# A change to a kernel

A Trainium2 kernel in raw Bass. Each change is traced through the code before it is run; then its result is given, and at the end why.

## The inputs

The reference program's inputs, by name, type and shape:

~~~text
L0_attn_a_x: float32 [4, 1024, 128]
L0_attn_a_cantor_coords: float32 [256]
L0_attn_a_Wq: float32 [128, 128]
L0_attn_a_Wk: float32 [128, 128]
L0_attn_a_Wv: float32 [128, 128]
L0_attn_a_Wo: float32 [128, 128]
L0_attn_a_bo: float32 [128]
L0_attn_b_Wq: float32 [128, 128]
L0_attn_b_bq: float32 [128]
L0_attn_b_Wk: float32 [128, 128]
L0_attn_b_bk: float32 [128]
L0_attn_b_Wv: float32 [128, 128]
L0_attn_b_bv: float32 [128]
L0_attn_b_Wo: float32 [128, 128]
L0_attn_b_bo: float32 [128]
L0_ffn_gate_w: float32 [128, 8]
L0_ffn_w1: float32 [8, 128, 512]
L0_ffn_w2: float32 [8, 512, 128]
~~~

## The kernel

This version passes the check below. Parts that the changes do not touch are left out, as marked.

~~~python
from contextlib import ExitStack
import numpy as np
import concourse.bass as bass
from concourse import mybir
F32 = mybir.dt.float32
BF16 = mybir.dt.bfloat16
U16 = mybir.dt.uint16
U32 = mybir.dt.uint32
I32 = mybir.dt.int32
ALU = mybir.AluOpType
ACT = mybir.ActivationFunctionType
AX_X = mybir.AxisListType.X
P = 128
B, S, C = 4, 1024, 128
H, D = 16, 8
J, G = 4, 4
ROWS = P // J
TB = S // P
TT = B * TB
QB = 64
NBLK = S // QB
# ... lines 22 to 24 left out
KEYS_A = 2 * QB
QH = 32
KEYS_H = QH + WIN
NG = 8
KEYS_B = QB + NG
EXT_B = NBLK * KEYS_B
GLOBALS = [int(v) for v in np.linspace(0, S - 1, NG).astype(np.int64)]
E, F = 8, 512
FC = F // P
# ... lines 34 to 39 stand in the diff
assert ST % LOT == 0
LOTS = ST // LOT
HB = NBLK // 2
HKEYS = 576
# ... lines 44 to 52 left out
RING = 3
# ... lines 54 to 59 left out
    return (np.ascontiguousarray(a, dtype=np.float32).view(np.uint32) >> 16).astype(np.uint16)
def constants():
# ... lines 62 to 79 left out
    stack = np.zeros((P, G), np.float32)
    stack[np.arange(P), (np.arange(P) // D) % G] = 1
    sums = np.broadcast_to(np.repeat(np.eye(G), D, axis=1).reshape(1, G * ROWS), (P, G * ROWS))
# ... lines 83 to 90 stand in the diff
class Signal:
    def __init__(self, ctx, nc, name, events, by=1):
        self.sem = ctx.enter_context(nc.semaphore(name))
# ... lines 94 to 98 left out
        self.engine, self.reached = engine, {}
    def wait_ge(self, signal, value):
        if self.reached.get(signal, 0) < value:
            self.engine.wait_ge(signal.sem, value)
            self.reached[signal] = value
def order(step):
# ... lines 105 to 107 left out
    def route(l, u):
        stages = []
        for b in range(u * B // U, (u + 1) * B // U):
            stages += [*(("moments", "f", l, b, h) for h in range(2)), *(("norm", "f", l, b, h) for h in range(4))]
        for c in range(UT // 4):
            stages += [("fturn", l, u, c), ("gates", l, u, c), ("tops", l, u, c)]
# ... lines 114 to 119 stand in the diff
        first, second = PAIRS[ring[0] % 3], PAIRS[(ring[0] + 1) % 3]
        ring[0] += 2
        return (*first, *second)
    def attention(l):
        n_tiles = B * TB
        beside = {}
# ... lines 126 to 169 left out
        for c, (p, slot) in enumerate((((11, "V"), (12, "V"), (18, "V"), (19, "V")),
                                       ((11, "M"), (12, "M"), (19, "M"), (20, "M")))[l]):
# ... lines 172 to 205 left out
        assert not beside
    def experts(l, early, late):
        step("load", l, 0, 0, None)
# ... lines 209 to 215 stand in the diff
                while done[i] < len(stages) and done[i] < len(stages) * (m - 1 - start) / within:
                    step(*stages[done[i]], (6, 7))
                    done[i] += 1
            if m < n_tiles:
                step("own_w1", *at(m), None)
# ... lines 221 to 232 stand in the diff
    experts(0, [*route(0, 1), ("scatter", 0, 1, 0, UT)], combine(0, 0) + prepare(1, 0))
    attention(1)
    experts(1, [*route(1, 1), ("scatter", 1, 1, 0, UT)], combine(1, 0))
    for stage in combine(1, 1):
# ... lines 237 to 240 left out
    if kind in ("keys", "queries", "values_in", "output", "gscore"):
        return [5]
    if kind in ("score", "exps"):
# ... lines 244 to 248 left out
    if kind in ("gquery", "fturn", "fold", "gturn", "gout"):
# ... lines 250 to 262 left out
def build(nc, x_in, w_a, bo_a, w_b, bo_b, b_cols_in, gate_w, w1, w2, masks_in, shifts_in, table_in, out):
    with ExitStack() as ctx:
        def sb(name, shape, dt=F32):
            return ctx.enter_context(nc.sbuf_tensor(name, shape, dt))
# ... lines 267 to 276 left out
        on = sb("on", [P, DEEP, P])
# ... lines 278 to 281 left out
        b_nat = sb("b_nat", [P, 2, C])
        b_cols = sb("b_cols", [P, 3])
        gate = sb("gate", [P, E])
# ... lines 285 to 291 stand in the diff
        veps = sb("veps", [P, TB])
        rstd = sb("rstd", [P, TB])
        shift = sb("shift", [P, TB])
        gq = sb("gq", [P, NG])
        gbd = sb("gbd", [P, H, NG])
        gp = sb("gp", [P, S])
        gs = sb("gs", [P, 4])
        turned = sb("turned", [P, NBLK * P])
        gpT = turned[:].rearrange("p (n q) -> p n q", q=P)
# ... lines 301 to 307 stand in the diff
        topi = sb("topi", [P, UT, 8], U32)
        topf = sb("topf", [P, UT, TOP])
# ... lines 310 to 312 left out
        wtop = sb("wtop", [P, U, TOP, UT, 1])
        hot = sb("hot", [P, TOP, UT, E])
        both = sb("both", [P, UT, E])
        whole = sb("whole", [P, UT, E])
        upto = sb("upto", [P, UT, E])
        rank = sb("rank", [P, UT, E])
        ones = sb("ones", [P, P])
        n_int = sb("n_int", [P, 2, E], U32)
# ... lines 321 to 341 stand in the diff
        shift_rows = (masks[:, 3 * P:4 * P], 2), (masks[:, 4 * P:5 * P], 2 + NG + 1)
        eye = table[:, 0:P]
# ... lines 344 to 353 stand in the diff
                           [list(whole_vz.ap[0]), [VZ, n * J], [ROWS, G], [1, D]])
        def vz_strip(part, blk, j):
            return bass.AP(vz[:].tensor, ((part * HB + blk) * J + j) * VZ, [list(vz[:].ap[0]), [ROWS, G], [1, D]])
        own_head = head_of.rearrange("p (h o) -> p h o", o=1).broadcast_to([P, H, NG])
        w1_flat = w1_sb[:].rearrange("c e f -> c (e f)")
        w2_flat = w2_sb[:].rearrange("f e k c -> f (e k c)")
# ... lines 360 to 370 stand in the diff
            return u * ST + n
        def tile_at(m):
            return m // ST, m % ST
# ... lines 374 to 378 left out
        stages, nth, fills, riding = [], {}, [0] * 8, set()
        def note(kind, *rest):
            key, bks = rest[:-1], rest[-1]
# ... lines 382 to 390 left out
        def fill(kind, *key, j=0):
            return nth[kind, key, j]
# ... lines 393 to 399 left out
        def events(kind):
            return [s[1:] for s in stages if s[0] == kind]
        def signal(name, its_events, by=1):
            return Signal(ctx, nc, name, its_events, by)
        full = [signal(f"full{i}", range(fills[i])) for i in range(8)]
        free = [signal(f"free{i}", range(fills[i])) for i in range(8)]
# ... lines 406 to 408 left out
        got_bo = [signal(f"got_bo{l}", [0], 16) for l in range(2)]
        got_w1, got_w2 = signal("got_w1", [0], 16), signal("got_w2", [0], 16)
# ... lines 411 to 417 stand in the diff
        centred = signal("centred", [key[:-1] for key in events("norm") if key[-1] == 0])
        normed = signal("normed", [(*key[:-1], t) for key in events("norm") for t in range(2 * key[-1], 2 * key[-1] + 2)])
        norms = [key[:-1] for key in events("norm") if key[-1] == 0]
# ... lines 421 to 435 left out
        ridden = signal("ridden", [s for s in stages if (s[0], s[1:]) in riding])
        routing = signal("routing", [(*key, what) for key in events("weigh") for what in ROUTING])
        wexp_done = signal("wexp_done", events("weigh"))
# ... lines 439 to 451 stand in the diff
                if kind in parts:
                    parts[kind](*rest)
            return step
# ... lines 455 to 476 left out
        def group_before(l, b, u, back=1):
# ... lines 478 to 483 left out
        def sync_program(engine):
            sp = Engine(engine)
            nc.sync.dma_start(x[:, 0:TB, :], x_dram[0]).then_inc(got_x[0].sem, 16)
            nc.sync.dma_start(table[:], table_in).then_inc(got_table.sem, 16)
# ... lines 488 to 493 left out
            def rows(l, b, u, bks):
                sp.wait_ge(negated, negated[l, b, u, "low"])
                sp.wait_ge(got_shifts, 16)
                before = attention_before(l, b)
                if before:
                    e_bk, e_n = fill("exps", *before, u * TG + TG - 1, j=J - 1)
                    sp.wait_ge(full[e_bk], e_n + 1)
                columns = slice(u * TG * BANK, (u + 1) * TG * BANK)
                for part in range(2):
                    strips = shifts[part:P:ROWS, columns].rearrange("j (r n) -> j r n", n=P)
                    for i in range(P // ROWS):
                        nc.sync.dma_start(strips[:, :, i * ROWS:(i + 1) * ROWS],
                                          neg[i * ROWS:i * ROWS + 4 * J, u % 2, part, :]).then_inc(row_in[u % 2].sem, 16)
            def load(l, u, lot, bks):
# ... lines 508 to 522 stand in the diff
                bk, nf = fill("second", l, u, n)
                sp.wait_ge(free[bk], nf + 1)
                if l:
                    for t in range(UT - 4, UT):
# ... lines 527 to 532 stand in the diff
                at = u * UT + t
# ... lines 534 to 540 stand in the diff
            mm, transpose = nc.tensor.matmul, nc.tensor.transpose
            def turn(l, b, c, bks):
                bk, n = fill("turn", l, b, c)
# ... lines 544 to 549 left out
            def keys(l, b, h, i, bks):
                bk, n = fill("keys", l, b, h, i)
                at, width = h * (S // 2, HKEYS)[l] + 512 * i, (512, HKEYS - 512)[i]
# ... lines 553 to 557 left out
            def queries(l, b, h, bks):
# ... lines 559 to 562 left out
            def score(l, b, t, bks):
# ... lines 564 to 577 left out
                for h in range(4):
                    blk = 2 * t + h // 2
                    part, cols = keys_of(l, blk)
                    first = cols.start + (QH * (h % 2) if l == 0 else 0)
# ... lines 582 to 587 left out
            def values_in(l, b, h, c, bks):
                n_keys, step = (KEYS_A, KEYS_B)[l], (QB, KEYS_B)[l]
# ... lines 590 to 597 left out
            def exps(l, b, t, bks):
                u = t // TG
                shift, n_rows = shift_rows[l]
# ... lines 601 to 616 left out
                for h in range(2):
                    blk = 2 * t + h
                    part, first = keys_of(l, blk)[0], keys_of(l, blk)[1].start
# ... lines 620 to 664 left out
            def fold(l, bks):
# ... lines 666 to 669 left out
                mm(bank[bk][:, 0:C], rden[:], w_attn[1][:, 3, :], start=True, stop=True).then_inc(full[bk].sem, 1)
# ... lines 671 to 688 left out
            def gturn(l, b, c, bks):
# ... lines 690 to 711 left out
            def fturn(l, u, c, bks):
                bk, n = fill("fturn", l, u, c)
# ... lines 714 to 720 stand in the diff
                ride, at = rides("gates", l, u, c)
                t_bk, t_n = fill("fturn", l, u, c)
# ... lines 723 to 730 left out
            def count(l, u, bks):
# ... lines 732 to 735 left out
                for j, counter in enumerate((ones[:], before)):
                    bk, n = fill("count", l, u, j=j)
                    first = at + (j * UT * E if ride else 0)
# ... lines 739 to 743 left out
            def xturn(l, u, n, bks):
                lot, r = n // LOT, (u * LOTS + n // LOT) % 2
# ... lines 746 to 752 stand in the diff
                second_weights[l, u, n] = nc.tensor.value_load(owner[0:1, u, n:n + 1], min_val=0, max_val=(E - 1) * F)
                m = nth_tile(u, n)
                bk, nf = fill("first", l, u, n)
# ... lines 756 to 758 left out
                pe.wait_ge(free[bk], nf)
# ... lines 760 to 763 left out
            def second(l, u, n, bks):
                weights = w2_flat[:, bass.DynSlice(second_weights.pop((l, u, n)), F)]
                bk, nf = fill("second", l, u, n)
                h_bk, h_n = fill("first", l, u, n)
                pe.wait_ge(free[h_bk], h_n + 1)
                pe.wait_ge(got_w2, 16)
                pe.wait_ge(free[bk], nf)
                for k in range(FC):
                    ins = mm(bank[bk][:, 0:C], hidT[:, nth_tile(u, n) % 2, k * P:(k + 1) * P], weights[:, k * C:(k + 1) * C],
                             start=k == 0, stop=k == FC - 1)
                ins.then_inc(full[bk].sem, 1)
# ... lines 775 to 779 left out
        def vector_program(engine):
            dve = Engine(engine)
            copy, ts, tt = nc.vector.tensor_copy, nc.vector.tensor_scalar, nc.vector.tensor_tensor
            stt, scan = nc.vector.scalar_tensor_tensor, nc.vector.tensor_tensor_scan
            nc.vector.memset(ones[:], 1.0).then_inc(made.sem, 1)
# ... lines 785 to 790 stand in the diff
                dve.wait_ge(*x_ready(l, b, h, site == "f"))
                tiles = range(4 * h, 4 * h + 4)
# ... lines 793 to 799 left out
                if h:
                    dve.wait_ge(measured, measured[site, l, b, h, "agg"])
                    ts(veps[:], mv[:, :, 1], EPS, None, ALU.add).then_inc(measured.sem, 1)
            def norm(site, l, b, h, bks):
# ... lines 804 to 809 left out
                stt(out=shift[:], in0=mv[:, :, 0], scalar=-1.0, in1=rstd[:], op0=ALU.mult, op1=ALU.mult).then_inc(
                    centred.sem, 1)
            def edges(l, b, bks):
# ... lines 813 to 815 left out
                if l == 0:
                    ends = ext[:, b % 2, :]
                    copy(ends[:, 0:PAD], ends[:, PAD:PAD + 1].broadcast_to([P, PAD]))
                    copy(ends[:, PAD + S:EXT_A], ends[:, PAD + S - 1:PAD + S].broadcast_to([P, PAD])).then_inc(edged.sem, 1)
# ... lines 820 to 825 left out
            def keys(l, b, h, i, bks):
                bk, n = fill("keys", l, b, h, i)
                width = (512, HKEYS - 512)[i]
# ... lines 829 to 834 left out
                ts(kk[:, h, 512 * i:512 * i + width], bank[bk][:, 0:width], b_cols[:, 1:2] if l else no_bias, None,
                   ALU.add).then_inc(free[bk].sem, 1)
            def score(l, b, t, bks):
                u = t // TG
                if group_before(l, b, u, 2):
                    dve.wait_ge(negated, negated[(*group_before(l, b, u, 2), "turned")])
# ... lines 841 to 843 left out
            def maxima(l, b, t, strips):
                n_keys, u = (KEYS_H, KEYS_B)[l], t // TG
                for j in strips:
                    bk, n = fill("score", l, b, t, j=j)
                    dve.wait_ge(full[bk], n + 1)
                    nc.vector.reduce_max(mx[:, u % 2, 4 * j:4 * j + 4],
                                         bank[bk][:, 0:4 * n_keys].rearrange("p (h k) -> p h k", h=4),
                                         AX_X).then_inc(free[bk].sem, 1)
            def rows(l, b, u, bks):
# ... lines 853 to 861 left out
                dve.wait_ge(negated, negated[l, b, u, "turned"])
                ts(neg[:, u % 2, 0, :], turned_mx[:, u % 2, :], -1.0, None, ALU.mult).then_inc(negated.sem, 1)
# ... lines 864 to 866 left out
            def sums(l, b, t, bks):
# ... lines 868 to 878 left out
                tt(on[:, t, :], bank[bk][:, 0:P], rden[:], ALU.mult).then_inc(free[bk].sem, 1)
# ... lines 880 to 903 left out
            def gquery_(l, b, bks):
# ... lines 905 to 914 left out
                tt(gbd[:], gq[:].rearrange("p (o n) -> p o n", o=1).broadcast_to([P, H, NG]), own_head,
                   ALU.mult).then_inc(gquery.sem, 1)
            def gmax_(l, b, bks):
                bk, n = fill("gscore", l, b, 1)
                dve.wait_ge(free[bk], n + 1)
                nc.vector.reduce_max(gs[:, 0:1], gp[:], AX_X).then_inc(gmax.sem, 1)
                dve.wait_ge(gmax, gmax[l, b, "max"])
                ts(gs[:, 1:2], gs[:, 0:1], -SCALE, None, ALU.mult).then_inc(gmax.sem, 1)
# ... lines 923 to 925 left out
            def gout_(l, b, bks):
# ... lines 927 to 931 left out
                stt(out=gsel[:], in0=bank[bk][:, 0:ROWS].rearrange("p (g d) -> p g d", g=G), scalar=gs[:, 3:4],
                    in1=own_group, op0=ALU.mult, op1=ALU.mult).then_inc(free[bk].sem, 1)
# ... lines 934 to 936 left out
                dve.wait_ge(gout_done, gout_done[l, b, "turned"])
                nc.vector.reduce_sum(gout[:, b % 2, :], gselT[:].rearrange("p g n -> p n g"), AX_X).then_inc(gout_done.sem, 1)
            def gates(l, u, c, bks):
# ... lines 940 to 943 left out
                copy(logits[:, 4 * c:4 * c + 4, :], bank[bk][:, at:at + 4 * E].rearrange("p (t n) -> p t n", t=4)).then_inc(
# ... lines 945 to 954 left out
            def weigh(l, u, bks):
                dve.wait_ge(topped, topped[l, u, UT // 4 - 1, "topi"])
                copy(topf[:], topi[:, :, 0:TOP]).then_inc(routing.sem, 1)
                tt(wdif[:], top[:, :, 1:2], top[:, :, 0:1], ALU.subtract).then_inc(routing.sem, 1)
# ... lines 959 to 964 left out
                tt(both[:], hot[:, 0], hot[:, 1], ALU.add).then_inc(routing.sem, 1)
            def weights(l, u, bks):
                dve.wait_ge(wexp_done, wexp_done[l, u])
                ts(wsum[:], wexp[:], 1.0, None, ALU.add).then_inc(routing.sem, 1)
                dve.wait_ge(routing, routing[l, u, "wsum"])
                nc.vector.reciprocal(wtop[:, u, 0], wsum[:]).then_inc(routing.sem, 1)
                dve.wait_ge(routing, routing[l, u, "wtop0"])
                tt(wtop[:, u, 1], wexp[:], wtop[:, u, 0], ALU.mult).then_inc(routing.sem, 1)
            def count(l, u, bks):
                ride, at = rides("count", l, u)
                for j, counts in enumerate((whole, rank)):
                    bk, n = fill("count", l, u, j=j)
                    first = at + (j * UT * E if ride else 0)
# ... lines 978 to 983 left out
            def tiles(l, u, bks):
# ... lines 985 to 989 left out
                tt(rank[:], rank[:], upto[:], ALU.add).then_inc(routing.sem, 1)
                dve.wait_ge(routing, routing[l, u, "rank1"])
                tt(rank[:], rank[:], whole[:], ALU.subtract).then_inc(routing.sem, 1)
                ts(n_int[:, 0], upto[:, UT - 1, :], P - 1.0, None, ALU.add).then_inc(routing.sem, 1)
                dve.wait_ge(routing, routing[l, u, "tiles1"])
                ts(n_int[:, 1], n_int[:, 0], P.bit_length() - 1, None, ALU.logical_shift_right).then_inc(routing.sem, 1)
                dve.wait_ge(routing, routing[l, u, "tiles2"])
                copy(n_flt[:, 0], n_int[:, 1]).then_inc(routing.sem, 1)
                dve.wait_ge(routing, routing[l, u, "tiles3"])
                scan(n_flt[:, 1], ones[:, 0:E], n_flt[:, 0], 0.0, ALU.mult, ALU.add).then_inc(routing.sem, 1)
                dve.wait_ge(routing, routing[l, u, "tiles4"])
                tt(n_flt[:, 2], n_flt[:, 1], n_flt[:, 0], ALU.subtract).then_inc(routing.sem, 1)
                dve.wait_ge(routing, routing[l, u, "tiles5"])
                stt(out=rank[:], in0=n_flt[:, 2:3, :].broadcast_to([P, UT, E]), scalar=float(P), in1=rank[:],
                    op0=ALU.mult, op1=ALU.add).then_inc(routing.sem, 1)
            def slots(l, u, bks):
                dve.wait_ge(routing, routing[l, u, "rank3"])
                for i in range(TOP):
                    if i:
                        dve.wait_ge(routing, routing[l, u, f"slot{i - 1}"])
                    tt(hit[:], hot[:, i], rank[:], ALU.mult).then_inc(routing.sem, 1)
                    dve.wait_ge(routing, routing[l, u, f"own{i}"])
                    nc.vector.reduce_sum(slot_f[:, i, :], hit[:], AX_X).then_inc(routing.sem, 1)
                dve.wait_ge(routing, routing[l, u, f"slot{TOP - 1}"])
                if l:
# ... lines 1015 to 1020 stand in the diff
                dve.wait_ge(routing, routing[l, u, "owner1"])
                nc.vector.reduce_sum(owner_f[:, 0, :], passed[:], AX_X).then_inc(routing.sem, 1)
                dve.wait_ge(routing, routing[l, u, "owner2"])
                ts(owner_f[:, 1, :], owner_f[:, 0, :], E - 1.0, float(F), ALU.min, ALU.mult).then_inc(routing.sem, 1)
# ... lines 1025 to 1028 left out
                copy(owner[:, u, :], owner_f[:, 1, :]).then_inc(routing.sem, 1)
            def own_w1(l, u, n, bks):
# ... lines 1031 to 1033 left out
                if m < AHEAD:
                    dve.wait_ge(*values_read(l, B - 1, TB - 1))
                else:
                    bk, nf = fill("first", l, *tile_at(m - AHEAD))
                    dve.wait_ge(full[bk], nf + 1)
                offset = nc.vector.value_load(owner[0:1, u, n:n + 1], min_val=0, max_val=(E - 1) * F)
                copy(w1_own[:, m % AHEAD, :], w1_flat[:, bass.DynSlice(offset, F)]).then_inc(w1_in.sem, 1)
            def second(l, u, n, bks):
                bk, nf = fill("second", l, u, n)
                dve.wait_ge(full[bk], nf + 1)
# ... lines 1044 to 1051 stand in the diff
                for i in range(TOP):
                    if i:
                        dve.wait_ge(added, added[l, u, t, i - 1])
                    stt(out=x[:, at, :], in0=got[:, t % 4, i, :], scalar=wtop[:, u, i, t], in1=x[:, at, :],
                        op0=ALU.mult, op1=ALU.add).then_inc(added.sem, 1)
            order(every({
                "moments": moments, "norm": norm, "edges": edges, "keys": keys, "score": score, "score2": score2, "rows": rows,
# ... lines 1059 to 1065 stand in the diff
            nc.scalar.dma_start(b_nat[:, 0, :], bo_a.broadcast_to([P, C])).then_inc(got_bo[0].sem, 16)
            nc.scalar.dma_start(gate[:], gate_w).then_inc(got_gate.sem, 16)
            nc.scalar.dma_start(w1_sb[:], w1.rearrange("e c f -> c e f")).then_inc(got_w1.sem, 16)
            nc.scalar.dma_start(w2_sb[:], w2.rearrange("e (k f) c -> f e k c", f=P)).then_inc(got_w2.sem, 16)
            nc.scalar.dma_start(w_attn[1][:], w_b.rearrange("m c e -> c m e")).then_inc(got_w[1].sem, 16)
            nc.scalar.dma_start(b_nat[:, 1, :], bo_b.broadcast_to([P, C])).then_inc(got_bo[1].sem, 16)
# ... lines 1072 to 1079 stand in the diff
                first = 0
                if site == "a":
                    to = xn
# ... lines 1083 to 1086 left out
                else:
                    to, first = fxn, b * TB % UT
                    u = b * TB // UT
                    if (l, u) != (0, 0):
# ... lines 1091 to 1097 stand in the diff
                act.wait_ge(full[bk], n + 1)
                before = (l, b - 2) if b > 1 else (l - 1, B - 2 + b) if l else None
# ... lines 1100 to 1103 left out
                copy(ext_body(l, b, c), bank[bk][:].rearrange("p (n q) -> p n q", q=QB)).then_inc(free[bk].sem, 1)
            def queries(l, b, h, bks):
# ... lines 1106 to 1112 left out
                activation(q_nat[:], bank[bk][:], ACT.Identity, bias=b_cols[:, 0:1] if l else no_bias).then_inc(free[bk].sem, 1)
            def values_in(l, b, h, c, bks):
# ... lines 1115 to 1118 left out
                if at >= RING:
                    was = at - RING
                    act.wait_ge(*values_read(was // 2 // B, was // 2 % B, was % 2 * 4 + 3))
                copy(vz_data(n_keys, at % RING, 4 * c, 4),
                     bank[bk][0:n_keys, :].rearrange("p (n g d) -> p n g d", g=G, d=D)).then_inc(free[bk].sem, 1)
# ... lines 1124 to 1131 left out
            def gscore(l, b, h, bks):
# ... lines 1133 to 1138 left out
                copy(gp[:, 512 * h:512 * h + 512], bank[bk][:]).then_inc(free[bk].sem, 1)
            def gmax_(l, b, bks):
                act.wait_ge(gmax, gmax[l, b, "shift"])
# ... lines 1142 to 1144 left out
                activation(gp[:], gp[:], ACT.Exp, bias=gs[:, 1:2], scale=SCALE, accum_out=gs[:, 2:3]).then_inc(gexp.sem, 1)
            def gturn(l, b, c, bks):
# ... lines 1147 to 1153 stand in the diff
                bk, n = fill("fturn", l, u, c)
                act.wait_ge(full[bk], n + 1)
                before = (l, u, c - 1) if c else (l, u - 1, UT // 4 - 1) if u else (l - 1, U - 1, UT // 4 - 1)
# ... lines 1157 to 1159 left out
                copy(gT[:], bank[bk][:]).then_inc(free[bk].sem, 1)
# ... lines 1161 to 1163 left out
            def xturn(l, u, n, bks):
                m = nth_tile(u, n)
                bk, nf = fill("xturn", l, u, n)
                act.wait_ge(full[bk], nf + 1)
                if m >= 2:
                    f_bk, f_n = fill("first", l, *tile_at(m - 2))
                    act.wait_ge(full[f_bk], f_n + 1)
                copy(xsT[:, m % 2, :], bank[bk][:, 0:P]).then_inc(free[bk].sem, 1)
            def first(l, u, n, bks):
                m = nth_tile(u, n)
                bk, nf = fill("first", l, u, n)
                act.wait_ge(full[bk], nf + 1)
                if m >= 2:
                    s_bk, s_n = fill("second", l, *tile_at(m - 2))
# ... lines 1178 to 1182 left out
        def gpsimd_program(engine):
            pool = Engine(engine)
            nc.gpsimd.memset(vz[:].rearrange("p r n j c -> p (r n j c)"), 0.0).then_inc(blank.sem, 1)
            def moments(site, l, b, h, bks):
# ... lines 1187 to 1194 left out
            def queries(l, b, h, bks):
# ... lines 1196 to 1206 left out
            def bias(l, b, bks):
# ... lines 1208 to 1212 left out
                nc.gpsimd.tensor_tensor(x[:, b * TB:(b + 1) * TB, :], x[:, b * TB:(b + 1) * TB, :],
                                        b_nat[:, l:l + 1, :].broadcast_to([P, TB, C]), ALU.add).then_inc(biased.sem, 1)
# ... lines 1215 to 1221 stand in the diff
                        pool.wait_ge(loaded[r], loaded[r][0, u, lot])
# ... lines 1223 to 1230 stand in the diff
                    pool.wait_ge(stored[r], stored[r][l, u, lot])
                if t >= 4:
                    pool.wait_ge(added, added[l, u, t - 4, TOP - 1])
                elif (l, u) != (0, 0):
                    l0, u0 = (l, u - 1) if u else (l - 1, U - 1)
                    pool.wait_ge(added, added[l0, u0, UT - 4 + t, TOP - 1])
                for i in range(TOP):
                    nc.gpsimd.indirect_dma_start(
                        got[:, t % 4, i, :], None, ys_dram[u],
                        bass.IndirectOffsetOnAxis(slot[:, u, i, t:t + 1], 0)).then_inc(fetched[t % 4].sem, 16)
# ... lines 1241 to 1247 stand in the diff
        block.scalar(scalar_program)
        block.gpsimd(gpsimd_program)
def kernel(**inputs):
# ... lines 1251 to 1255 left out
    masks, shifts, table = constants()
# ... lines 1257 to 1278 left out
        args.append(nc.dram_tensor(name, arr.shape, mybir.dt.from_np(arr.dtype), kind="ExternalInput").ap())
# ... lines 1280 to 1282 left out
~~~

## The check

Each version is built for the chip and then run in the instruction-level simulator with its race detector on. The run must end, and the outputs must be finite and agree with the reference within bounds. A version can fail by a data race, a semaphore race, a deadlock, NaN or inf, wrong values, a read of memory that it has not written, or a refusal by the build. The simulator fills memory that was never written with NaN and refuses most reads of bytes that still belong to an earlier tile.

## Change 1, to the kernel above

~~~diff
--- before.py
+++ after.py
@@ -34,6 +34,7 @@
 U = 2
 UT = TT // U
 TOP = 2
+CW = C + 3 * TOP
 ST = UT * TOP + E - 1
 LOT = 3
 AHEAD = 3
@@ -83,8 +84,11 @@
     before = (np.arange(P)[:, None] < np.arange(P)[None, :]).astype(np.float32)
     slot_tiles = np.tile(np.arange(ST, dtype=np.float32), (P, 1))
     experts = np.tile(np.arange(E, dtype=np.float32), (P, 1))
+    p = np.arange(P, dtype=np.float32)[:, None]
+    own_slots = P * np.arange(ST, dtype=np.float32) + p + 1
+    returns = (P * (1 + np.arange(UT))[:, None] + P * UT * np.arange(TOP)).reshape(1, UT * TOP) + p
     table = np.concatenate([np.eye(P, dtype=np.float32), cols, heads, stack, experts, sums, before,
-                            slot_tiles], axis=1)
+                            slot_tiles, own_slots, returns, p], axis=1)
     return bf16_bits(masks), bf16_bits(shifts.reshape(P, -1)), np.ascontiguousarray(table.astype(np.float32))
 PAIRS = ((0, 1), (2, 3), (6, 7))
 RIDE = "ride"
@@ -114,6 +118,8 @@
         return [*stages, ("weigh", l, u), ("count", l, u), ("weights", l, u), ("tiles", l, u), ("slots", l, u),
                 ("owners", l, u)]
     def combine(l, u):
+        if (l, u) == (1, 1):
+            return [("back", l, u, q) for q in range(UT // 4)] + [("join", l, u, 4 * q + 3) for q in range(UT // 4)]
         return [("fetch", l, u, t) for t in range(3)] + [("add", l, u, t) for t in range(UT)]
     ring = [0]
     def pairs():
@@ -209,7 +215,7 @@
         if l == 0:
             step("fold", 1, (6, 7))
         n_tiles, at = U * ST, lambda m: (l, m // ST, m % ST)
-        beside = [(early, 0, ST // 2), (late, ST + 4, ST - 8)]
+        beside = [(early, 0, ST // 2), (late, ST + 4, ST - (8, -4)[l])]
         done = [0, 0]
         for m in range(n_tiles + 3):
             for i, (stages, start, within) in enumerate(beside):
@@ -221,12 +227,16 @@
             if 0 <= m - 1 < n_tiles:
                 if (m - 1) % LOT == 0 and m - 1 + LOT < n_tiles:
                     step("load", l, (m - 1 + LOT) // ST, (m - 1 + LOT) % ST // LOT, None)
+                if l == 1 and m - 1 >= ST and (m - 1) % LOT == 0:
+                    step("place", l, 1, (m - 1 - ST) // LOT, None)
                 step("xturn", *at(m - 1), None)
             if 0 <= m - 2 < n_tiles:
                 step("first", *at(m - 2), None)
             if 0 <= m - 3 < n_tiles:
                 step("second", *at(m - 3), None)
-        assert done == [len(early), len(late)]
+        assert done[0] == len(early)
+        for stage in late[done[1]:]:
+            step(*stage, (6, 7))
     for stage in prepare(0, 0):
         step(*stage, (6, 7))
     attention(0)
@@ -285,7 +295,7 @@
         w1_sb = sb("w1_sb", [P, E, F])
         w2_sb = sb("w2_sb", [P, E, FC, C])
         masks = sb("masks", [P, 5 * P], BF16)
-        table = sb("table", [P, P + 1 + H + G + E + G * ROWS + P + ST])
+        table = sb("table", [P, P + 1 + H + G + E + G * ROWS + P + 2 * ST + UT * TOP + 1])
         power = sb("power", [P, TB])
         stats = sb("stats", [P, TB, 6])
         mv = sb("mv", [P, TB, 2])
@@ -301,7 +311,7 @@
         gsel = sb("gsel", [P, G, D])
         gselT = sb("gselT", [P, G, NG])
         gout = sb("gout", [P, 2, NG])
-        fxn = sb("fxn", [P, UT, C])
+        fxn = sb("fxn", [P, UT, CW])
         gT = sb("gT", [P, 4 * P])
         logits = sb("logits", [P, UT, E])
         top = sb("top", [P, UT, 8])
@@ -321,21 +331,27 @@
         n_flt = sb("n_flt", [P, 3, E])
         hit = sb("hit", [P, UT, E])
         slot_f = sb("slot_f", [P, TOP, UT])
+        mine = sb("mine", [P, LOT, TOP])
+        picked = sb("picked", [P, LOT, 2, TOP])
+        place = sb("place", [P, 2, LOT, 2])
+        place_u = sb("place_u", [P, 2, LOT], U32)
         slot = sb("slot", [P, U, TOP, UT], U32)
         passed = sb("passed", [1, ST, E])
         owner_f = sb("owner_f", [1, 2, ST])
         owner = sb("owner", [1, U, ST], I32)
         shared, at = pt[:].rearrange("p r j n -> p (r j n)"), 0
         tile_views = []
-        for n, r in ((LOT * C, 2), (P, 2), (F, AHEAD), (F, 2)):
+        for n, r in ((LOT * CW, 2), (P, 2), (F, AHEAD), (F, 2)):
             tile_views.append(shared[:, at:at + r * n].rearrange("p (r n) -> p r n", r=r))
             at += r * n
         xs, xsT, w1_own, hidT = tile_views
-        xs = xs.rearrange("p r (n c) -> p r n c", c=C)
+        xs = xs.rearrange("p r (n c) -> p r n c", c=CW)
         ys = sb("ys", [P, 2, LOT, C])
         got = sb("got", [P, 4, TOP, C])
-        xs_dram = [nc.dram_tensor(f"xs_dram{u}", (ST * P, C), F32, kind="Internal").ap() for u in range(U)]
+        width = (C, CW)
+        xs_dram = [nc.dram_tensor(f"xs_dram{u}", (ST * P, width[u]), F32, kind="Internal").ap() for u in range(U)]
         ys_dram = [nc.dram_tensor(f"ys_dram{u}", (ST * P, C), F32, kind="Internal").ap() for u in range(U)]
+        back_dram = nc.dram_tensor("back_dram", (P + TOP * UT * P, C), F32, kind="Internal").ap()
         bank = [ctx.enter_context(nc.psum_tensor(f"bank{i}", [P, 512], F32)) for i in range(8)]
         windows = [masks[:, half * P:(half + 1) * P] for half in range(2)]
         query_rows = masks[:, 2 * P:3 * P]
@@ -344,10 +360,10 @@
         no_bias = table[:, P:P + 1]
         at = P + 1
         table_ap = []
-        for n in (H, G, E, G * ROWS, P, ST):
+        for n in (H, G, E, G * ROWS, P, ST, ST, UT * TOP, 1):
             table_ap.append(table[:, at:at + n])
             at += n
-        head_of, stack_of, iota_e, stack_sums, before, iota_s = table_ap
+        head_of, stack_of, iota_e, stack_sums, before, iota_s, own_slots, returns, iota_p = table_ap
         def vz_data(partitions, part, first, n):
             whole_vz = vz[0:partitions]
             return bass.AP(whole_vz.tensor, (part * HB + first) * J * VZ,
@@ -360,11 +376,15 @@
         x_dram = x_in.rearrange("b (t p) c -> b p t c", p=P)
         out_dram = out.rearrange("b (t p) c -> b p t c", p=P)
         n_zeros = NBLK * P
-        zero_parts = range(0, ST * C, n_zeros)
+        zero_parts = [range(0, ST * width[u], n_zeros) for u in range(U)]
         def ext_body(l, b, c):
             if l == 0:
                 return ext[:, b % 2, PAD + 512 * c:PAD + 512 * c + 512].rearrange("p (n q) -> p n q", q=QB)
             return ext[:, b % 2, :].rearrange("p (n k) -> p n k", k=KEYS_B)[:, 8 * c:8 * c + 8, 0:QB]
+        back_views = [got[:].rearrange("p r i c -> p (r i c)"), gp[:], turned[:, 0:S], turned[:, S:2 * S]]
+        back_views = [v.rearrange("p (i n) -> p i n", i=TOP) for v in back_views]
+        def goes_back(l, u):
+            return (l, u) == (1, 1)
         def tile_of(half, j):
             return pt[:, half, j, :].rearrange("p (h g q) -> p h g q", g=G, q=QH)
         def nth_tile(u, n):
@@ -411,7 +431,7 @@
         got_masks, got_shifts = signal("got_masks", [0], 16), signal("got_shifts", [0], 16)
         made = signal("made", ["ones", "zeros", "power", "edge", "mx"])
         blank = signal("blank", [0])
-        zeroed = [signal(f"zeroed{u}", zero_parts, 16) for u in range(U)]
+        zeroed = [signal(f"zeroed{u}", zero_parts[u], 16) for u in range(U)]
         measured = signal("measured", [(*key, what) for key in events("moments")
                                        for what in ("bn", "agg", "veps")[:2 + key[-1]]])
         scaled = signal("scaled", [key[:-1] for key in events("moments") if key[-1]])
@@ -439,13 +459,19 @@
         scattered = [signal(f"scattered{u}", [(l, u) for l in range(2)], 16 * UT * TOP) for u in range(U)]
         loaded = [signal(f"loaded{r}", [key for key in events("load") if (key[1] * LOTS + key[2]) % 2 == r], 16)
                   for r in range(2)]
+        tagged = signal("tagged", ["meta"], TOP + 1)
+        placed = signal("placed", [(*key, what) for key in events("place") for what in ("mine", "picked", "place", "rows")])
+        sent = [signal(f"sent{r}", [key for key in events("place") if (key[1] * LOTS + key[2]) % 2 == r], 16 * LOT)
+                for r in range(2)]
+        returned = [signal(f"returned{q}", [(1, 1)], 16 * TOP) for q in range(UT // 4)]
         w1_in = signal("w1_in", events("own_w1"))
         stored = [signal(f"stored{r}", [(*key[:2], key[2] // LOT) for key in events("second")
-                                        if key[2] % LOT == LOT - 1 and nth_tile(*key[1:]) // LOT % 2 == r], 16)
+                                        if not goes_back(*key[:2]) and key[2] % LOT == LOT - 1 and nth_tile(*key[1:]) // LOT % 2 == r], 16)
                   for r in range(2)]
-        fetched = [signal(f"fetched{r}", [(l, u, t) for l in range(2) for u in range(U) for t in range(UT) if t % 4 == r],
+        fetched = [signal(f"fetched{r}", [(l, u, t) for l in range(2) for u in range(U) for t in range(UT)
+                                          if t % 4 == r and not goes_back(l, u)],
                           16 * TOP) for r in range(4)]
-        added = signal("added", [(*key, i) for key in events("add") for i in range(TOP)])
+        added = signal("added", [(*key, i) for key in [s[1:] for s in stages if s[0] in ("add", "join")] for i in range(TOP)])
         written = signal("written", [(u, t) for u in range(U) for t in range(3, UT, 4)], 16)
         def every(parts):
             def step(kind, *rest):
@@ -508,15 +534,17 @@
                 xs_tiles = xs_dram[u].rearrange("(n p) c -> p n c", p=P)
                 nth = u * LOTS + lot
                 sp.wait_ge(scattered[u], scattered[u][l, u])
+                if goes_back(l, u) and lot >= 2:
+                    sp.wait_ge(placed, placed[l, u, lot - 2, "picked"])
                 if nth < 2:
                     sp.wait_ge(*values_read(l, B - 1, TB - 1))
                 else:
                     bk, n = fill("xturn", l, *tile_at((nth - 2) * LOT + LOT - 1))
                     sp.wait_ge(full[bk], n + 1)
-                nc.sync.dma_start(xs[:, nth % 2, :, :], xs_tiles[:, lot * LOT:(lot + 1) * LOT, :]).then_inc(
+                nc.sync.dma_start(xs[:, nth % 2, :, 0:width[u]], xs_tiles[:, lot * LOT:(lot + 1) * LOT, :]).then_inc(
                     loaded[nth % 2].sem, 16)
             def second(l, u, n, bks):
-                if n % LOT != LOT - 1:
+                if n % LOT != LOT - 1 or goes_back(l, u):
                     return
                 lot, r = n // LOT, (u * LOTS + n // LOT) % 2
                 ys_tiles = ys_dram[u].rearrange("(n p) c -> p n c", p=P)
@@ -527,6 +555,24 @@
                         sp.wait_ge(fetched[t % 4], fetched[t % 4][0, u, t])
                 nc.sync.dma_start(ys_tiles[:, lot * LOT:(lot + 1) * LOT, :], ys[:, r, :, :]).then_inc(
                     stored[r].sem, 16)
+            def back(l, u, q, bks):
+                for r in range(2):
+                    lot = LOTS - 1 - (u * LOTS + LOTS - 1 - r) % 2
+                    sp.wait_ge(sent[r], sent[r][l, u, lot])
+                if q == 0:
+                    for t in range(UT - 4, UT):
+                        sp.wait_ge(added, added[l, 0, t, TOP - 1])
+                elif q == 1:
+                    bk, n = fill("gturn", l, B - 1, NBLK // 4 - 1)
+                    sp.wait_ge(full[bk], n + 1)
+                else:
+                    bk, n = fill("gout", l, B - 1)
+                    sp.wait_ge(full[bk], n + 1)
+                for i in range(TOP):
+                    first = P + (i * UT + 4 * q) * P
+                    nc.sync.dma_start(back_views[q][:, i, :].rearrange("p (t c) -> p t c", c=C),
+                                      back_dram[first:first + 4 * P, :].rearrange("(t p) c -> p t c", p=P)).then_inc(
+                        returned[q].sem, 16)
             def add(l, u, t, bks):
                 if l == 0 or t % 4 != 3:
                     return
@@ -534,7 +580,7 @@
                 b, tb = at // TB, at % TB
                 sp.wait_ge(added, added[l, u, t, TOP - 1])
                 nc.sync.dma_start(out_dram[b][:, tb - 3:tb + 1, :], x[:, at - 3:at + 1, :]).then_inc(written.sem, 16)
-            order(every({"rows": rows, "load": load, "second": second, "add": add}))
+            order(every({"rows": rows, "load": load, "second": second, "back": back, "add": add, "join": add}))
             sp.wait_ge(written, written[U - 1, UT - 1])
         def tensor_program(engine):
             pe = Engine(engine)
@@ -714,7 +760,7 @@
                 pe.wait_ge(free[bk], n)
                 for t in range(4 * c, 4 * c + 4):
                     pe.wait_ge(normed, normed["f", l, u * B // U + t // TB, t % TB])
-                    ins = transpose(bank[bk][:, (t % 4) * P:(t % 4 + 1) * P], fxn[:, t, :], eye)
+                    ins = transpose(bank[bk][:, (t % 4) * P:(t % 4 + 1) * P], fxn[:, t, 0:C], eye)
                 ins.then_inc(full[bk].sem, 1)
             def gates(l, u, c, bks):
                 bk, n = fill("gates", l, u, c)
@@ -746,7 +792,7 @@
                 bk, nf = fill("xturn", l, u, n)
                 pe.wait_ge(loaded[r], loaded[r][l, u, lot])
                 pe.wait_ge(free[bk], nf)
-                transpose(bank[bk][:, 0:P], xs[:, r, n % LOT, :], eye).then_inc(full[bk].sem, 1)
+                transpose(bank[bk][:, 0:P], xs[:, r, n % LOT, 0:C], eye).then_inc(full[bk].sem, 1)
             second_weights = {}
             def first(l, u, n, bks):
                 pe.wait_ge(routing, routing[l, u, "owned"])
@@ -785,6 +831,7 @@
             nc.vector.memset(turned[:], 0.0).then_inc(made.sem, 1)
             nc.vector.memset(power[:], -0.5).then_inc(made.sem, 1)
             nc.vector.memset(kk[:, :, HKEYS:KCOLS], 0.0).then_inc(made.sem, 1)
+            nc.vector.memset(fxn[:, :, C:CW], 0.0)
             nc.vector.memset(mx[:], 0.0).then_inc(made.sem, 1)
             dve.wait_ge(made, made["mx"])
             def moments(site, l, b, h, bks):
@@ -1015,6 +1062,28 @@
                     for t in range(UT - 4, UT):
                         dve.wait_ge(fetched[t % 4], fetched[t % 4][0, u, t])
                 copy(slot[:, u], slot_f[:]).then_inc(routing.sem, 1)
+                if goes_back(l, u):
+                    dve.wait_ge(routing, routing[l, u, "wtop1"])
+                    copy(fxn[:, :, C:C + TOP], returns.rearrange("p (t i) -> p t i", i=TOP)).then_inc(tagged.sem, 1)
+                    ts(fxn[:, :, C + TOP:C + 2 * TOP], slot_f[:].rearrange("p i t -> p t i"), 1.0, None, ALU.add).then_inc(
+                        tagged.sem, 1)
+                    copy(fxn[:, :, C + 2 * TOP:CW], wtop[:, u, :, :, 0].rearrange("p i t -> p t i")).then_inc(tagged.sem, 1)
+            def place_(l, u, lot, bks):
+                r = (u * LOTS + lot) % 2
+                dve.wait_ge(loaded[r], loaded[r][l, u, lot])
+                about = xs[:, r, :, C:CW].rearrange("p n (k i) -> p n k i", i=TOP)
+                tt(mine[:], about[:, :, 1, :], own_slots[:, lot * LOT:(lot + 1) * LOT].rearrange(
+                    "p (n o) -> p n o", o=1).broadcast_to([P, LOT, TOP]), ALU.is_equal).then_inc(placed.sem, 1)
+                dve.wait_ge(placed, placed[l, u, lot, "mine"])
+                for k in range(2):
+                    ins = tt(picked[:, :, k, :], about[:, :, 2 * k, :], mine[:], ALU.mult)
+                ins.then_inc(placed.sem, 1)
+                dve.wait_ge(placed, placed[l, u, lot, "picked"])
+                if lot >= 2:
+                    dve.wait_ge(sent[r], sent[r][l, u, lot - 2])
+                nc.vector.reduce_sum(place[:, r], picked[:], AX_X).then_inc(placed.sem, 1)
+                dve.wait_ge(placed, placed[l, u, lot, "place"])
+                ts(place_u[:, r, :], place[:, r, :, 0], iota_p, None, ALU.max).then_inc(placed.sem, 1)
             def owners(l, u, bks):
                 tt(passed[:], iota_s[0:1, :].rearrange("p (s o) -> p s o", o=1).broadcast_to([1, ST, E]),
                    n_flt[0:1, 1:2, :].broadcast_to([1, ST, E]), ALU.is_ge).then_inc(routing.sem, 1)
@@ -1044,8 +1113,24 @@
                 nth = (l * U + u) * LOTS + n // LOT
                 if nth >= 2:
                     was = nth - 2
-                    dve.wait_ge(stored[nth % 2], stored[nth % 2][was // LOTS // U, was // LOTS % U, was % LOTS])
-                copy(ys[:, nth % 2, n % LOT, :], bank[bk][:, 0:C]).then_inc(free[bk].sem, 1)
+                    was = was // LOTS // U, was // LOTS % U, was % LOTS
+                    gone = sent if goes_back(*was[:2]) else stored
+                    dve.wait_ge(gone[nth % 2], gone[nth % 2][was])
+                if goes_back(l, u):
+                    dve.wait_ge(placed, placed[l, u, n // LOT, "place"])
+                    r = (u * LOTS + n // LOT) % 2
+                    ts(ys[:, nth % 2, n % LOT, :], bank[bk][:, 0:C], place[:, r, n % LOT, 1:2], None, ALU.mult).then_inc(
+                        free[bk].sem, 1)
+                else:
+                    copy(ys[:, nth % 2, n % LOT, :], bank[bk][:, 0:C]).then_inc(free[bk].sem, 1)
+            def join(l, u, t, bks):
+                q, at = t // 4, u * UT + t - 3
+                dve.wait_ge(returned[q], returned[q][l, u])
+                for i in range(TOP):
+                    if i:
+                        dve.wait_ge(added, added[l, u, t, i - 1])
+                    tt(x[:, at:at + 4, :], x[:, at:at + 4, :], back_views[q][:, i, :].rearrange("p (t c) -> p t c", c=C),
+                       ALU.add).then_inc(added.sem, 1)
             def add(l, u, t, bks):
                 at = u * UT + t
                 dve.wait_ge(fetched[t % 4], fetched[t % 4][l, u, t])
@@ -1059,7 +1144,7 @@
                 "sums": sums, "patch": patch, "output": output, "fold": fold, "gquery": gquery_, "gmax": gmax_,
                 "gpart": gpart_, "gout": gout_, "gates": gates, "tops": tops, "weigh": weigh, "weights": weights, "count": count, "tiles": tiles,
                 "slots": slots, "owners": owners, "own_w1": own_w1,
-                "second": second, "add": add}))
+                "place": place_, "second": second, "add": add, "join": join}))
         def scalar_program(engine):
             act = Engine(engine)
             copy, activation = nc.scalar.copy, nc.scalar.activation
@@ -1072,8 +1157,8 @@
             act.wait_ge(made, made["zeros"])
             for u in range(U):
                 slots_of = xs_dram[u].rearrange("(p n) c -> p (n c)", p=P)
-                for at in zero_parts:
-                    n = min(n_zeros, ST * C - at)
+                for at in zero_parts[u]:
+                    n = min(n_zeros, ST * width[u] - at)
                     nc.scalar.dma_start(slots_of[:, at:at + n], turned[:, 0:n]).then_inc(zeroed[u].sem, 16)
             def norm(site, l, b, h, bks):
                 act.wait_ge(centred, centred[site, l, b])
@@ -1091,7 +1176,7 @@
                         l0, u0 = (l, u - 1) if u else (l - 1, U - 1)
                         act.wait_ge(scattered[u0], scattered[u0][l0, u0])
                 for t in range(2 * h, 2 * h + 2):
-                    activation(to[:, first + t, :], x[:, b * TB + t, :], ACT.Identity, bias=shift[:, t:t + 1],
+                    activation(to[:, first + t, 0:C], x[:, b * TB + t, :], ACT.Identity, bias=shift[:, t:t + 1],
                                scale=rstd[:, t:t + 1]).then_inc(normed.sem, 1)
             def turn(l, b, c, bks):
                 bk, n = fill("turn", l, b, c)
@@ -1147,7 +1232,7 @@
                 bk, n = fill("gturn", l, b, c)
                 act.wait_ge(full[bk], n + 1)
                 for u0 in range(U):
-                    act.wait_ge(zeroed[u0], zeroed[u0][zero_parts[-1]])
+                    act.wait_ge(zeroed[u0], zeroed[u0][zero_parts[u0][-1]])
                 copy(gpT[0:QB, 4 * c:4 * c + 4, :], bank[bk][0:QB, :].rearrange("p (n q) -> p n q", q=P)).then_inc(
                     free[bk].sem, 1)
             def fturn(l, u, c, bks):
@@ -1215,7 +1300,9 @@
             def scatter(l, u, first, last, bks):
                 pool.wait_ge(normed, normed["f", l, (u + 1) * B // U - 1, TB - 1])
                 pool.wait_ge(routing, routing[l, u, "placed"])
-                pool.wait_ge(zeroed[u], zeroed[u][zero_parts[-1]])
+                if goes_back(l, u):
+                    pool.wait_ge(tagged, tagged["meta"])
+                pool.wait_ge(zeroed[u], zeroed[u][zero_parts[u][-1]])
                 if l:
                     for lot in (LOTS - 2, LOTS - 1):
                         r = (u * LOTS + lot) % 2
@@ -1223,8 +1310,19 @@
                 for t in range(first, last):
                     for i in range(TOP):
                         nc.gpsimd.indirect_dma_start(
-                            xs_dram[u], bass.IndirectOffsetOnAxis(slot[:, u, i, t:t + 1], 0), fxn[:, t, :],
+                            xs_dram[u], bass.IndirectOffsetOnAxis(slot[:, u, i, t:t + 1], 0), fxn[:, t, 0:width[u]],
                             None).then_inc(scattered[u].sem, 16)
+            def second(l, u, n, bks):
+                if not goes_back(l, u):
+                    return
+                lot, nth = n // LOT, (l * U + u) * LOTS + n // LOT
+                r = (u * LOTS + lot) % 2
+                bk, nf = fill("second", l, u, n)
+                pool.wait_ge(placed, placed[l, u, lot, "rows"])
+                pool.wait_ge(free[bk], nf + 1)
+                nc.gpsimd.indirect_dma_start(
+                    back_dram, bass.IndirectOffsetOnAxis(place_u[:, r, n % LOT:n % LOT + 1], 0), ys[:, nth % 2, n % LOT, :],
+                    None).then_inc(sent[r].sem, 16)
             def fetch(l, u, t, bks):
                 for lot in (LOTS - 2, LOTS - 1):
                     r = (u * LOTS + lot) % 2
@@ -1241,7 +1339,7 @@
             def add(l, u, t, bks):
                 if t + 3 < UT:
                     fetch(l, u, t + 3, bks)
-            order(every({"moments": moments, "queries": queries, "bias": bias, "scatter": scatter, "fetch": fetch, "add": add}))
+            order(every({"moments": moments, "queries": queries, "bias": bias, "scatter": scatter, "second": second, "fetch": fetch, "add": add}))
         block.sync(sync_program)
         block.tensor(tensor_program)
         block.vector(vector_program)
~~~

### Trace

1. The diff in order.
 - Constants: CW = 128 + 3·2 = 134. `table` gains own_slots (39 columns), returns (32) and p (1).
 - Schedule: combine(1,1) becomes four `back` then four `join`. `late` is stretched for l = 1 and its rest flushed. `place` runs every third tile of (1,1).
 - Buffers: fxn and xs widen to CW; mine, picked, place, place_u and back_dram are new; xs_dram[1] has width 134; back_views reuse got, gp and turned.
 - Signals: zeroed per u; tagged, placed, sent, returned new; stored and fetched lose (1,1); added gains joins.
 - Programs: sync load, second, back; PE slices 0:C; DVE memset, tags, place_, second, join; ACT zeroing and norm; Pool scatter and second.

2. Table: the new width is P+1+H+G+E+G*ROWS+P+2*39+32+1, and the concatenation adds [P,39], (1,32)+(P,1) = [P,32] and [P,1]. The slicing tuple `(H, G, E, G * ROWS, P, ST, ST, UT * TOP, 1)` follows the same order, so the columns agree. New SBUF is about 0.8 KiB per partition; the total cannot be formed.

3. Shared views: 2·402 + 256 + 1536 + 1024 = 3620 elements, up from 3584. `tile_of` takes h, 4, 32 from each `pt[:, half, j, :]`; four h per tile gives 2·4·512 = 4096. The declaration of pt is left out; this shape fits.

4. Zeroing: xs_dram[1] has 39·134 = 5226 elements per partition. Starts are 0, 2048, 4096, and the last length is 1130. Three DMAs match three events of `zeroed[1]`.

5. Are fxn's last six columns written before scatter (0,1) reads `fxn[:, t, 0:134]`? `memset(fxn[:, :, C:CW], 0.0)` carries no increment, but `memset(mx...)` follows it and DVE waits for "mx". The Trainium skill's VectorE page has a held or drained next operation and its TensorE page has ACT/DVE as strict FIFO; the later DVE routing increments, which Pool awaits as "placed", come long after. The bytes are zero and written.

6. Tags for (1,1): returns, slot+1 and weights are three DVE writes, each +1 on tagged, whose single event has by = 3. Pool waits for 3. wtop1 and slot1 are awaited before the reads. Could scatter (0,1) still be reading those columns? ACT's norm for (1,0) waits `scattered[u0]` for (0,1), and DVE's routing depends on those norms. Ordered.

7. Matching: a slot at tile n, partition p is row 128n+p; own_slots holds 128n+p+1, and the tag holds slot+1. A padding row of xs_dram[1] holds either zero fill or an l = 0 row with zero tags, so it never matches numbers ≥ 1. A real row matches exactly one choice, since its two experts differ. `picked` takes k=0 return row and k=1 weight; the X sum gives [P,3,2] for `place[:, r]`. Padding gets row max(0,p) = p and weight 0; its product is finite because the l = 0 rows are finite.

8. Return addresses: the tag is 128(1+t+16i)+p, at most 4223, while back_dram has 128+4096 = 4224 rows. `back` reads from 128+(16i+4q)·128 as (t p), the same mapping. Each of rows 128..4223 is written once. `join` for t = 4q+3 uses at = 16+4q, so x matches.

9. Rings for (1,1): place uses r = (13+lot)%2, ys uses (39+lot)%2: equal. Lot 0 of (1,1) waits `stored` of (1,0) lot 11; lot 1 waits lot 12; lot 2 waits sent of lot 0. Lot 12 waits sent of lot 10. `sent` grows by 48 per lot and Pool issues three DMAs of 16. Could lot+2 fill the count of lot early? Its DMAs need "rows" of lot+2, which comes after DVE's wait on sent of lot. Closed.

10. xs reuse: load of lot ≥ 2 waits `placed[... lot - 2, "picked"]` and the transpose of lot−2. Lots 0 and 1 replace (1,0) lots 11 and 12, read only by PE, whose full is awaited. mine, picked and place each have a wait between writer and reader; place_u's rewrite follows the wait on sent.

11. Progress: place of lot is at m−1 = 39+3·lot; second of lot−2's final tile, m−3 = 39+3·lot−4, is two trips earlier. Load of lot precedes place of lot by three trips. Pool's second needs DVE's second of the same step, which needs PE's second of that step, its own "place" and older sends or stores. Pool's fetch t+3 needs added t−1, an older step. No cycle appears.

12. Late: for l = 1, start 43, within 43; at m−1 = 80 the bound is 19·37/43 = 16.3, so 17 stages run and the flush does two. Joins follow all adds, so `added` keeps stage order. For l = 0 the window is still 31.

13. back: for r = 0, lot = 12−25%2 = 11; for r = 1, 12−24%2 = 12; the parities of 24 and 25 agree with sent[0] and sent[1]. got waits the last four adds of (1,0); gp waits the last gturn (c = 3) of batch 3; turned waits gout of batch 3. Each follows the buffer's last printed reader, and ACT earlier waited for the zeroing reads. returned counts two DMAs of 16.

14. Operands: DVE second has one PSUM input and a [P,1] SBUF scalar, writing SBUF; Pool touches no PSUM, only ys and place_u. place_u is U32 from exact floats.

15. Do back_dram writes collide? Padding of different tiles on partition p goes to row p: 4992−4096 = 896 padding slots over 128 rows, so about seven per row, with no wait between DMAs of one lot. The skill's DMA page says DMAs on one queue are not ordered in their writes. Within one DMA the indices are unique, and rows 0..127 are never read, so no value depends on the winner. Whether the detector compares the dynamic rows of indirect writes is not settled by the printed lines.

16. Weighing: values, counts and progress close. The riskiest new access is the Pool scatter into back_dram. Its live rows close by uniqueness and by `sp.wait_ge(sent[r], ...)`, while its discard rows leave a possible data race. The forecast is a pass, with B as the main alternative.

Verdict before the run: it passes the check (chance of passing: 64 in 100).

### Result

The version failed with a data race.

~~~text
RaceCondition: Single-core race (core 0)
WRITE(back_dram) without proper synchronization with prior op WRITE(back_dram) that updates sent1 to 304, but this WRITE only waited on sent1 >= 288. Both are SDMA packets (numbered per (queue, engine) ring, over the whole run, in the order their producers registered them): prior is packet #260 on SWDGE queue 0 (qPoolDynamic) engine 0; current is packet #261 on SWDGE queue 0 (qPoolDynamic) engine 0: same ring (engine 0), but no packet from #260 up to (not including) #261 carries DMB or WB, and a bit on the later packet itself orders nothing before it. Remedy: DMB or WB on the earlier packet (o [cut]
Prior Instruction I-23205 :  PL DMACopy out=[dt.float32@back_dram_set:[[128, 4224], [1, 128]]] in=[dt.float32@ys_set+384:[[768, 128], [1, 128]], dt.uint32@place_u_set+3:[[6, 128], [1, 1]], R[Pool_last_index_23203]] queue=qPoolDynamic mode=Copy oob_is_err=True cce_op=AluOpType.bypass single_packet=False ant_dge_precooked=False  update:S[sent1]+=16
Current Instruction I-23209 :  PL DMACopy out=[dt.float32@back_dram_set:[[128, 4224], [1, 128]]] in=[dt.float32@ys_set+512:[[768, 128], [1, 128]], dt.uint32@place_u_set+4:[[6, 128], [1, 1]], R[Pool_last_index_23207]] queue=qPoolDynamic mode=Copy oob_is_err=True cce_op=AluOpType.bypass single_packet=False ant_dge_precooked=False  update:S[sent1]+=16
~~~

## Trying a fix

Step 15 found this: the two `back_dram` writes come from lot 12's first and second tiles, `sent1` at 304 against a wait for 288 = 6·48, and can meet only in discard rows. A repair gives every slot its own discard row, which also covers neighbouring lots.

~~~diff
--- before.py
+++ after.py
@@ -87,5 +87,5 @@
     p = np.arange(P, dtype=np.float32)[:, None]
     own_slots = P * np.arange(ST, dtype=np.float32) + p + 1
-    returns = (P * (1 + np.arange(UT))[:, None] + P * UT * np.arange(TOP)).reshape(1, UT * TOP) + p
+    returns = (P * (1 + ST + np.arange(UT))[:, None] + P * UT * np.arange(TOP)).reshape(1, UT * TOP) + p
     table = np.concatenate([np.eye(P, dtype=np.float32), cols, heads, stack, experts, sums, before,
                             slot_tiles, own_slots, returns, p], axis=1)
@@ -352,5 +352,5 @@
         xs_dram = [nc.dram_tensor(f"xs_dram{u}", (ST * P, width[u]), F32, kind="Internal").ap() for u in range(U)]
         ys_dram = [nc.dram_tensor(f"ys_dram{u}", (ST * P, C), F32, kind="Internal").ap() for u in range(U)]
-        back_dram = nc.dram_tensor("back_dram", (P + TOP * UT * P, C), F32, kind="Internal").ap()
+        back_dram = nc.dram_tensor("back_dram", ((1 + ST) * P + TOP * UT * P, C), F32, kind="Internal").ap()
         bank = [ctx.enter_context(nc.psum_tensor(f"bank{i}", [P, 512], F32)) for i in range(8)]
         windows = [masks[:, half * P:(half + 1) * P] for half in range(2)]
@@ -570,5 +570,5 @@
                     sp.wait_ge(full[bk], n + 1)
                 for i in range(TOP):
-                    first = P + (i * UT + 4 * q) * P
+                    first = (1 + ST) * P + (i * UT + 4 * q) * P
                     nc.sync.dma_start(back_views[q][:, i, :].rearrange("p (t c) -> p t c", c=C),
                                       back_dram[first:first + 4 * P, :].rearrange("(t p) c -> p t c", p=P)).then_inc(
@@ -1084,5 +1084,6 @@
                 nc.vector.reduce_sum(place[:, r], picked[:], AX_X).then_inc(placed.sem, 1)
                 dve.wait_ge(placed, placed[l, u, lot, "place"])
-                ts(place_u[:, r, :], place[:, r, :, 0], iota_p, None, ALU.max).then_inc(placed.sem, 1)
+                tt(place_u[:, r, :], place[:, r, :, 0], own_slots[:, lot * LOT:(lot + 1) * LOT], ALU.max).then_inc(
+                    placed.sem, 1)
             def owners(l, u, bks):
                 tt(passed[:], iota_s[0:1, :].rearrange("p (s o) -> p s o", o=1).broadcast_to([1, ST, E]),
~~~

Padding slots now go to rows 1 to 4992, each by its own number in `own_slots`; live rows are 5120 to 9215, inside 9216. The maximum picks the live row whenever there is one, so no row is written twice. SBUF and semaphore counts stay as they were. The remaining risk is a fault in `back` or `join`, which the stopped run may not have reached, or a refusal of the U32 output of `tt`. Chance of passing: 86 in 100.

The patched version passed the check.

The run confirms that separate discard rows cure the race. The scatters into `back_dram` are as unordered as before and it passes, so the detector compares actual rows. `back`, `join` and the U32 output of `tt` passed too; the patched version was not run on a chip. No overlap is given up. The cost is 4992 more DRAM rows, and `iota_p` is left unused. The printed lines show no other shared row to mend.

## Why change 1 failed

The deciding rule, in the message and the Trainium skill's DMA page, is that one ring does not order a write after an earlier write. `place_u` made that matter by sending an unmatched slot to row p whatever its tile. Before the change no scatter had a discard row: within one `(l, u)` those into `xs_dram` go to distinct slots, and so need no order among themselves.

A chip would not be harmed: `back` reads only from row `P` up, so nothing reads rows 0 to 127.

The trace in hindsight. Step 15 reached the colliding rows, then left them open: "Whether the detector compares the dynamic rows of indirect writes is not settled by the printed lines." Step 16 ranked a pass above it. Apart from the doubt about the detector, all that step 15 set against the race was that nobody reads those rows. The check counts any two accesses to the same memory, at least one of them a write, that nothing orders, whether or not anyone reads the result. The printed lines already gave such pairs wherever two tiles of a lot discard on one partition.

Step 12 is off by one. The last m is 80, so m−1 is 79 and the bound is 19·36/43 = 15.9: 16 stages run and the flush does three. The order of stages is unaffected.

Step 5 leans on a drain and FIFO order for the memset, although the VectorE page says the drain is not a visibility fence. The message does not blame that memset, and it stands unchanged in the patched version, which passes.

To carry over. When a scatter sends unwanted rows to a shared dump row, count how many DMAs in flight can hit one row: two unordered writes fail a race check even if no one reads the row.
